# A change to a kernel

A Trainium2 kernel in raw Bass. Each change is traced through the code before it is run; then its result is given, and at the end why.

## The inputs

From the reference program:

~~~python
kernel_name = 'mk_gnn_resnorm_d4_gnn_r32_79ebe5'
~~~

The reference program's inputs, by name, type and shape:

~~~text
x: float32 [256, 768]
src: int32 [4352]
dst: int32 [4352]
L0_gnn_W1: float32 [768, 6144]
L0_gnn_a_src1: float32 [8, 768]
L0_gnn_a_dst1: float32 [8, 768]
L0_gnn_b1: float32 [6144]
L0_gnn_W2: float32 [6144, 768]
L0_gnn_a_src2: float32 [1, 768]
L0_gnn_a_dst2: float32 [1, 768]
L0_gnn_b2: float32 [768]
L1_gnn_W: float32 [768, 768]
L1_gnn_b: float32 [768]
L2_gnn_W1: float32 [768, 2048]
L2_gnn_att_src1: float32 [4, 512]
L2_gnn_att_dst1: float32 [4, 512]
L2_gnn_b1: float32 [2048]
L2_gnn_W2: float32 [2048, 768]
L2_gnn_att_src2: float32 [1, 768]
L2_gnn_att_dst2: float32 [1, 768]
L2_gnn_b2: float32 [768]
L3_gnn_W: float32 [64, 64]
L3_gnn_attn_l: float32 [1, 12, 64]
L3_gnn_attn_r: float32 [1, 12, 64]
L3_gnn_W_res: float32 [64, 64]
~~~

## The kernel

This version passes the check below. Parts that the changes do not touch are left out, as marked.

~~~python
from contextlib import ExitStack
import concourse.bass as bass
from concourse import mybir
F32 = mybir.dt.float32
F32R = mybir.dt.float32r
BF16 = mybir.dt.bfloat16
I32 = mybir.dt.int32
ALU = mybir.AluOpType
ACT = mybir.ActivationFunctionType
P = 128
BANK = 512
NEG_SLOPE = 0.2
ATT_EPS = 1e-16
LN_EPS = 1e-5
MASKED = -1e30
class GatLayer:
    def __init__(self, heads, width, att, head, pair, w1, w2, w2_used, w1_k, w2_k):
        self.heads, self.width = heads, width
        self.att, self.head, self.pair = att, head, pair
        self.w1, self.w2, self.w2_used = w1, w2, w2_used
        self.w1_k, self.w2_k = w1_k, w2_k
        self.blocks = width // P
        self.pairs = self.blocks // 2
def gnn_kernel(nc, x, src, dst,
# ... lines 25 to 28 left out
    N, D = x.shape
    T = N // P
    KD = D // P
    XP = KD // 2
    EC = src.shape[0] // P
    H0, C0 = l0_as1.shape
    H2, C2 = l2_as1.shape
    H3, C3 = l3_al.shape[1], l3_al.shape[2]
    assert T == 2 and KD % 2 == 0 and C0 == D and H3 * C3 == D and 2 * C3 == P and EC % 2 == 0
    KU = KD // 2
    UNIT = KU * D
    RING = T * D // N
    LEAD = EC % RING + RING
    LATE = 3 * RING
# ... lines 43 to 45 left out
    HEAD_PIECES = {D: [(0, BANK), (BANK, D - BANK)], C2: [(0, C2)]}
    HEAD_AT = {D: 0, C2: BANK}
    ACC_PIECES = [[(0, BANK), (BANK, D - BANK)], [(0, D - BANK), (D - BANK, BANK)]]
    with ExitStack() as ctx:
        def sb(name, shape, dt=F32):
            return ctx.enter_context(nc.sbuf_tensor(name, shape, dt))
        def sem(name):
            return ctx.enter_context(nc.semaphore(name))
        w_raw = sb("w_raw", [P, 4, UNIT])
        w_hi = sb("w_hi", [P, 4, UNIT], F32R)
        w_lo = sb("w_lo", [P, 4, UNIT], F32R)
        x_nat = sb("x_nat", [P, T, D])
# ... lines 58 to 64 left out
        z_pos = sb("z_pos", [P, 2, N])
        z_hi = sb("z_hi", [P, KD, N], F32R)
        z_lo = sb("z_lo", [P, KD, N], F32R)
        att_vec = sb("att_vec", [P, 2, D])
        product = sb("product", [P, 2, D], BF16)
        count = sb("count", [P, T, N])
        absent = sb("absent", [P, T, N])
        count_loop = sb("count_loop", [P, T, N])
        absent_loop = sb("absent_loop", [P, T, N])
        conv_t = sb("conv_t", [P, T, N])
        score_src = sb("score_src", [P, T])
        score_dst = sb("score_dst", [P, T])
        score_diag = sb("score_diag", [P, T, P])
        logit = sb("logit", [P, T, N])
        top = sb("top", [P, T])
        neg_top = sb("neg_top", [P, T])
        neg_max = sb("neg_max", [P, T])
        expd = sb("expd", [P, T, N])
        attn = sb("attn", [P, T, N])
        denom = sb("denom", [P, T])
        rdenom = sb("rdenom", [P, T])
        at_hi = sb("at_hi", [P, T, N], F32R)
        at_lo = sb("at_lo", [P, T, N], F32R)
        at_f32 = z_pos[:, :, :]
        NB = L0.heads * L0.blocks + L2.heads * L2.blocks
        bias_col = sb("bias_col", [P, 3, NB])
        bias_now = sb("bias_now", [P, 3, L0.blocks])
        y = z[:, :, :].rearrange("p k n -> p (k n)").rearrange("p (t d) -> p t d", t=T)
        stats = sb("stats", [P, T, 2, 6])
        mean_var = sb("mean_var", [P, T, 2])
        var_eps = sb("var_eps", [P, T])
        rstd = sb("rstd", [P, T])
        minus_half = sb("minus_half", [P, T])
        ident = sb("ident", [P, P])
        ones = sb("ones", [P, P])
        zeros = sb("zeros", [P, P], F32R)
        iota_i = sb("iota_i", [P, N], I32)
        iota_b = sb("iota_b", [P, N], BF16)
        edge_i = sb("edge_i", [P, 2, EC], I32)
        edge_f = sb("edge_f", [P, 2, EC])
        degree = sb("degree", [P, T])
        dinv = sb("dinv", [P, T])
        w3 = sb("w3", [P, P])
        w3res = sb("w3res", [P, P])
        attn3_t = sb("attn3_t", [P, 2 * H3])
        w3_att = sb("w3_att", [P, KD, 4])
        onehot = h_raw[:, :, :].rearrange("p t d -> p (t d)").bitcast(BF16)[:, 0:RING * 2 * N]\
            .rearrange("p (c e n) -> p c e n", c=RING, e=2)
        padded = z[:, :, :].rearrange("p k n -> p (k n)")[:, 0:5 * P].rearrange("p (a n) -> p a n", a=5)
        HG = H3 // 2
        KC = P + 4
        whole = w_raw[:, :, :].rearrange("p a n -> p (a n)")
        taken = [0]
        def cut(size):
            taken[0] += size
            return whole[:, taken[0] - size:taken[0]]
        xt3 = cut(KD * N).rearrange("p (k n) -> p k n", k=KD)
        w3_wide = cut(KD * KC).rearrange("p (k n) -> p k n", k=KD)
        ft3 = cut(T * H3 * (C3 + 1)).rearrange("p (t h c) -> p t h c", t=T, h=H3)
        count_t = cut(T * N).rearrange("p (t n) -> p t n", t=T)
        exp3 = cut(2 * 2 * T * N).rearrange("p (b e t n) -> p b e t n", b=2, e=2, t=T)
        weight3 = cut(2 * T * N).rearrange("p (b t n) -> p b t n", b=2, t=T)
        discard3 = z[:, :, :].rearrange("p k n -> p (k n)").bitcast(BF16).rearrange("p (j n) -> p j n", n=N)
        sel3 = w_hi[0:2 * H3, 0, 0:H3 * P].rearrange("p (h n) -> p h n", h=H3)
        src_rows = w_hi[0:2 * H3, 1, 0:N]
        dst_rows = w_hi[0:2 * H3, 1, N:3 * N]
        src_parts = w_hi[:, 1, 3 * N:3 * N + T * 2 * H3].rearrange("p (t a h) -> p t a h", t=T, a=2)
        dst_parts = w_hi[:, 2, 0:T * 4 * H3].rearrange("p (t r a h) -> p t r a h", t=T, r=2, a=2)
        sel_col = sb("sel_col", [P, H3])
        score3 = sb("score3", [P, T, 2, H3])
        fifth3 = sb("fifth3", [P, T, 2, H3])
        top3 = sb("top3", [P, T, H3])
        neg_top3 = sb("neg_top3", [P, T, H3])
        neg_max3 = sb("neg_max3", [P, T, H3])
        shift3 = sb("shift3", [P, T, 2, H3])
        denom3 = sb("denom3", [P, T, H3])
        rdenom3 = sb("rdenom3", [P, T, H3])
        heads_ps = ctx.enter_context(nc.psum_tensor("heads_ps", [P, 4 * BANK], F32))
        acc_ps = ctx.enter_context(nc.psum_tensor("acc_ps", [P, 3 * BANK], F32))
        misc_ps = ctx.enter_context(nc.psum_tensor("misc_ps", [P, BANK], F32))
        AGG_BANK = [0, 2, 3]
        WARM_HEAD, WARM_SCORES, WARM_SOFTMAX, WARM_NORM, WARM_SHIFTS, WARM_EXPS = 10, 15, 14, 14, 20, 12
# ... lines 147 to 170 left out
        w3_scored = sem("w3_scored")
        w3_ready = sem("w3_ready")
        bias_now_ready = sem("bias_now_ready")
        xt_turned = sem("xt_turned")
        xt_hi_ready = sem("xt_hi_ready")
        xt_lo_ready = sem("xt_lo_ready")
        h_done = sem("h_done")
        w2_used = sem("w2_used")
        h_copied = sem("h_copied")
        h_hi_ready = sem("h_hi_ready")
        h_lo_ready = sem("h_lo_ready")
        scores_ready = sem("scores_ready")
        diag_ready = sem("diag_ready")
        scores_spread = sem("scores_spread")
        logit_masked = sem("logit_masked")
        logit_summed = sem("logit_summed")
        logit_ready = sem("logit_ready")
        exp_ready = sem("exp_ready")
        exp_counted = sem("exp_counted")
        rdenom_ready = sem("rdenom_ready")
        attn_ready = sem("attn_ready")
        attn_turned = sem("attn_turned")
        at_hi_ready = sem("at_hi_ready")
        at_lo_ready = sem("at_lo_ready")
        at_f32_ready = sem("at_f32_ready")
# ... lines 196 to 208 left out
        xb_ready = sem("xb_ready")
        w3_widened = sem("w3_widened")
        count_turned = sem("count_turned")
        count_t_ready = sem("count_t_ready")
        sel_col_ready = sem("sel_col_ready")
        sel_ready = sem("sel_ready")
        xt3_ready = sem("xt3_ready")
        ft3_done = sem("ft3_done")
        ft3_ready = sem("ft3_ready")
        res3_done = sem("res3_done")
        res3_ready = sem("res3_ready")
        score3_ready = sem("score3_ready")
        src_split = sem("src_split")
        src_turned = sem("src_turned")
        src_rows_ready = sem("src_rows_ready")
        src_spread = sem("src_spread")
        masked3 = sem("masked3")
        neg_top3_ready = sem("neg_top3_ready")
        neg_max3_ready = sem("neg_max3_ready")
        shift3_ready = sem("shift3_ready")
        dst_split = sem("dst_split")
        dst_turned = sem("dst_turned")
        dst_rows_ready = sem("dst_rows_ready")
        dst_spread = sem("dst_spread")
        exp3_ready = sem("exp3_ready")
        exp3_maxed = sem("exp3_maxed")
        weight3_ready = sem("weight3_ready")
# ... lines 236 to 241 left out
        block = ctx.enter_context(nc.Block())
        def pair_ps(ps, p):
            return ps[:, p * BANK:(p + 1) * BANK].rearrange("p (c n) -> p c n", c=2)
        def src_bank(p):
            return pair_ps(misc_ps, 0) if p == 0 else pair_ps(acc_ps, p % 3)
        def wide_ps(t, g):
            o = (2 * t + g) * BANK
            return heads_ps[:, o:o + KD // 2 * KC].rearrange("p (k n) -> p k n", k=KD // 2)
        def features_ps(t, g):
            return wide_ps(t, g)[:, :, 0:P].rearrange("p k (c n) -> p k c n", c=2)
        def sums_ps(t, g):
            o = (2 * t + g) * BANK
            return heads_ps[:, o:o + HG * (C3 + 1)].rearrange("p (h n) -> p h n", h=HG)
        def spread(row, rows=P):
            return row.rearrange("(a n) -> a n", a=1).broadcast_to([rows, row.shape[0]])
        def add_residuals(engine, g):
            cols = slice(g * HG * C3, (g + 1) * HG * C3)
            for t in range(T):
                engine.wait_ge(scaled3, g * T + t + 1)
                engine.tensor_tensor(y[:, t, cols], y[:, t, cols], xb[:, t, cols], ALU.add)\
                    .then_inc(summed3[g], 1)
        @block.sync
        def _(sp):
            def load_first(L, w1, i):
                w = w1.rearrange("(k p) n -> p k n", p=P)
                for j in range(2):
                    if not (L is L0 and isinstance(i, int) and i == 0):
                        sp.wait_ge(split_lo[j], i + L.w1)
                    sp.dma_start(
                        w_raw[:, j, 0:L.w1_k * L.width].rearrange("p (k n) -> p k n", k=L.w1_k),
                        w[:, j * L.w1_k:(j + 1) * L.w1_k, bass.ds(i * L.width, L.width)],
                    ).then_inc(raw_landed[j], 16)
            def load_second(L, w2, i):
                w = w2.rearrange("(k p) n -> p k n", p=P)
                for j in range(2):
                    if not (L is L0 and isinstance(i, int) and i == 0):
                        sp.wait_ge(split_lo[2 + j], i + L.w2)
                    sp.dma_start(
                        w_raw[:, 2 + j, 0:L.w2_k * D].rearrange("p (k n) -> p k n", k=L.w2_k),
                        w[:, bass.ds(i * L.blocks + j * L.w2_k, L.w2_k), :],
                    ).then_inc(raw_landed[2 + j], 16)
            def load_vectors(L, a_src, a_dst, i):
                width = a_src.shape[1]
                if not (L is L0 and isinstance(i, int) and i == 0):
                    sp.wait_ge(scores_ready, i * 2 * T + 2 * T * L.att)
                for e, a in enumerate((a_src, a_dst)):
                    row = a[bass.ds(i, 1), :] if a.shape[0] > 1 else a[0:1, :]
                    sp.dma_start(att_vec[:, e, 0:width], row.broadcast_to([P, width]))\
                        .then_inc(vec_landed, 16)
            def load_vectors2(L, a_src, a_dst):
                sp.wait_ge(scores_ready, 2 * T * (L.att + L.heads))
                for e, a in enumerate((a_src, a_dst)):
                    sp.dma_start(att_vec[:, e, :], a[0:1, :].broadcast_to([P, D])).then_inc(vec_landed, 16)
            def load_bias(l, b):
                if l:
                    sp.wait_ge(y_ready, 2 * T * l)
                for t in range(T):
                    sp.dma_start(xb[:, t, :], spread(b)).then_inc(bias_landed, 16)
# ... lines 300 to 346 left out
        def _(act):
            act.dma_start(edge_i[:, 1, :], src.rearrange("(p c) -> p c", p=P)).then_inc(edges_landed, 16)
            def split_slot(j, use, size):
                act.wait_ge(raw_landed[j], 16 * use + 16)
                act.activation(w_hi[:, j, 0:size], w_raw[:, j, 0:size], ACT.Copy).then_inc(split_hi[j], 1)
            def first_slots(L, i):
                for j in range(2):
                    if not (L is L0 and isinstance(i, int) and i == 0):
                        act.wait_ge(h_done, T * (L.head + i))
                    split_slot(j, i + L.w1, L.w1_k * L.width)
            def second_slot(L, i, j):
                if L is L2 and isinstance(i, int) and i == 0:
                    act.wait_ge(out_done, 2 * T * 2)
                elif not (isinstance(i, int) and i == 0):
                    act.wait_ge(w2_used, i * 2 + (L.w2_used - 2 + j + 1))
                split_slot(2 + j, i + L.w2, L.w2_k * D)
            def xt_high(e):
                for p in range(XP):
                    act.wait_ge(xt_turned, XP * e + p + 1)
                    act.activation(xt_hi[:, 2 * p:2 * p + 2, :], pair_ps(acc_ps, p), ACT.Copy)\
                        .then_inc(xt_hi_ready, 1)
            def exps(a):
                act.wait_ge(logit_ready, 2 * a + 2)
                for d in range(T):
                    act.activation(expd[:, d, :], logit[:, d, :], ACT.Exp, bias=neg_max[:, d:d + 1])\
                        .then_inc(exp_ready, 1)
            def copy_h(L, i, t):
                first = L is L0 and isinstance(i, int) and i == 0
                act.wait_ge(h_done, (i + L.head) * T + t + 1)
                if t == 0 and not first:
                    act.wait_ge(h_lo_ready, i + L.head)
                if t == 0 and first:
                    act.wait_ge(onehot_used, EC)
                at = HEAD_AT[L.width] + 2 * t * BANK
                act.activation(h_raw[:, t, 0:L.width], heads_ps[:, at:at + L.width], ACT.Copy)\
                    .then_inc(h_copied, 1)
# ... lines 383 to 404 left out
                def elu_half(p):
                    g = i * L.pairs + (L.pair + p)
                    act.wait_ge(agg_done, g + 1)
                    if not first:
                        act.wait_ge(z_lo_ready, i * L.pairs + (L.pair + p + 1 - L.pairs))
                    for c in range(2):
                        k = 2 * p + c
                        act.activation(z[:, k, :], pair_ps(heads_ps, AGG_BANK[p])[:, c, :], ACT.Exp,
                                       bias=bias_now[:, 0, k:k + 1]).then_inc(elu_exp, 1)
                def z_high(p):
                    act.wait_ge(z_ready, i * L.pairs + (L.pair + p + 1))
                    act.activation(z_hi[:, 2 * p:2 * p + 2, :], z[:, 2 * p:2 * p + 2, :], ACT.Copy)\
                        .then_inc(z_hi_ready, 1)
# ... lines 418 to 424 left out
            def copy_conv():
                act.wait_ge(conv_turned, 1)
                act.wait_ge(dinv_ready, 1)
                for s in range(T):
                    act.activation(conv_t[:, s, :], pair_ps(misc_ps, 0)[:, s, :], ACT.Copy,
                                   scale=dinv[:, s:s + 1]).then_inc(conv_ready, 1)
            def second_attention(L, next_slots):
# ... lines 432 to 437 left out
                act.wait_ge(h_lo_ready, L.head + L.heads)
                act.wait_ge(scores_ready, 2 * T * (a + 1))
                for t in range(T):
                    act.activation(h_raw[:, t, :], acc_ps[:, t * D:(t + 1) * D], ACT.Copy)\
                        .then_inc(h_copied, 1)
                exps(a)
                act.wait_ge(attn_turned, a + 1)
                act.activation(at_f32.rearrange("p s n -> p (s n)"), misc_ps[:, :], ACT.Copy)\
                    .then_inc(at_f32_ready, 1)
            xt_high(0)
# ... lines 448 to 454 left out
            xt_high(2)
            head(L2, 0, (L2, 1))
            with act.Fori(1, L2.heads - 1) as i:
                head(L2, i, (L2, i + 1))
            head(L2, L2.heads - 1, None)
            second_attention(L2, [])
            act.wait_ge(count_turned, 1)
            act.activation(count_t[:, :, :].rearrange("p t n -> p (t n)"), misc_ps[:, :], ACT.Copy)\
                .then_inc(count_t_ready, 1)
            for p in range(XP):
                act.wait_ge(xt_turned, XP * 3 + p + 1)
                act.activation(xt3[:, 2 * p:2 * p + 2, :], pair_ps(acc_ps, p), ACT.Copy).then_inc(xt3_ready, 1)
            act.wait_ge(src_turned, 1)
            act.activation(src_rows, misc_ps[0:2 * H3, 0:N], ACT.Copy).then_inc(src_rows_ready, 1)
            for t in range(T):
                for g in range(2):
                    act.activation(ft3[:, t, g * HG:(g + 1) * HG, 0:C3], features_ps(t, g), ACT.Copy)\
                        .then_inc(ft3_ready, 1)
            act.wait_ge(res3_done, 1)
            for t in range(T):
                act.activation(xb[:, t, :], heads_ps[:, 2 * t * BANK:2 * t * BANK + D], ACT.Copy)\
                    .then_inc(res3_ready, 1)
            act.wait_ge(dst_turned, 1)
            act.activation(dst_rows, misc_ps[0:2 * H3, :], ACT.Copy).then_inc(dst_rows_ready, 1)
            for h in range(H3):
                act.wait_ge(dst_spread, h + 1)
                if h >= 2:
                    act.wait_ge(exp3_maxed, h - 1)
                for s in range(T):
                    for e, by_src in enumerate((score3, fifth3)):
                        ins = act.activation(exp3[:, h % 2, e, s, :], pair_ps(acc_ps, h % 3)[:, e, :], ACT.Exp,
                                             bias=by_src[:, s, 0, h:h + 1])
                ins.then_inc(exp3_ready, 1)
        @block.gpsimd
        def _(pool):
            pool.memset(z[:, :, :], 0.0).then_inc(padded_zeroed, 1)
            pool.iota(iota_i[:, :], pattern=[[1, N]], base=0, channel_multiplier=0).then_inc(iota_ready, 1)
            pool.memset(ident[:, :], 0.0).then_inc(consts_zeroed, 1)
            pool.memset(ones[:, :], 1.0)
            pool.memset(zeros[:, :].bitcast(F32), 0.0)
            pool.memset(w3[:, :], 0.0)
            pool.memset(w3res[:, :], 0.0)
            pool.memset(w3_att[:, :, :], 0.0)
            pool.memset(minus_half[:, :], -0.5)
            pool.wait_ge(consts_zeroed, 1)
            pool.affine_select(out=ident[:, :], in_=ident[:, :], compare_op=ALU.not_equal, fill=1.0,
                               base=0, pattern=[[-1, P]], channel_multiplier=1).then_inc(consts_ready, 1)
            def low_slot(j, use, size):
                pool.wait_ge(split_hi[j], use + 1)
                pool.tensor_tensor(w_lo[:, j, 0:size], w_raw[:, j, 0:size], w_hi[:, j, 0:size].bitcast(F32),
                                   ALU.subtract).then_inc(split_lo[j], 1)
            def head(L, i, next_first):
                last = isinstance(i, int) and i == L.heads - 1
# ... lines 508 to 514 left out
                for p in range(L.pairs):
                    pool.wait_ge(z_hi_ready, i * L.pairs + (L.pair + p + 1))
                    ks = slice(2 * p, 2 * p + 2)
                    pool.tensor_tensor(z_lo[:, ks, :], z[:, ks, :], z_hi[:, ks, :].bitcast(F32),
                                       ALU.subtract).then_inc(z_lo_ready, 1)
                if not last:
                    low_slot(3, i + L.w2, L.w2_k * D)
                elif next_first is not None:
                    Ln, n = next_first
                    low_slot(1, n + Ln.w1, Ln.w1_k * Ln.width)
            def rstd_of(l):
                for t in range(T):
                    pool.wait_ge(var_ready, T * l + t + 1)
                    pool.tensor_scalar(var_eps[:, t:t + 1], mean_var[:, t, 1:2], LN_EPS, None, ALU.add)\
                        .then_inc(eps_added, 1)
                    pool.wait_ge(eps_added, T * l + t + 1)
                    pool.tensor_tensor(rstd[:, t:t + 1], var_eps[:, t:t + 1], minus_half[:, t:t + 1], ALU.pow)\
                        .then_inc(rstd_ready, 1)
            def add_bias(l):
                pool.wait_ge(bias_landed, 16 * T * (l + 1))
                for t in range(T):
                    if l:
                        pool.wait_ge(x_ready, T * (l - 1) + t + 1)
                    pool.tensor_tensor(xb[:, t, :], xb[:, t, :], x_nat[:, t, :], ALU.add)\
                        .then_inc(xb_ready, 1)
# ... lines 540 to 560 left out
            pool.memset(ft3[:, :, :, C3:C3 + 1], 1.0)
            pool.tensor_tensor(sel_col[0:2 * H3, :], ident[0:2 * H3, 0:H3], ident[0:2 * H3, H3:2 * H3], ALU.add)\
                .then_inc(sel_col_ready, 1)
            pool.wait_ge(sel_col_ready, 1)
            pool.tensor_copy(sel3, sel_col[0:2 * H3, :].rearrange("p (h a) -> p h a", a=1)
                             .broadcast_to([2 * H3, H3, P])).then_inc(sel_ready, 1)
            rstd_of(2)
            pool.wait_ge(res3_ready, T)
# ... lines 569 to 571 left out
        def _(dve):
            def low_slot(j, use, size):
                dve.wait_ge(split_hi[j], use + 1)
                dve.tensor_tensor(w_lo[:, j, 0:size], w_raw[:, j, 0:size], w_hi[:, j, 0:size].bitcast(F32),
                                  ALU.subtract).then_inc(split_lo[j], 1)
            def xt_low(e):
                for p in range(XP):
                    dve.wait_ge(xt_hi_ready, XP * e + p + 1)
                    ks = slice(2 * p, 2 * p + 2)
                    dve.tensor_tensor(xt_lo[:, ks, :], pair_ps(acc_ps, p), xt_hi[:, ks, :].bitcast(F32),
                                      ALU.subtract).then_inc(xt_lo_ready, 1)
            def attention(a, width, masks, tile_of, tile_ready, value, meanwhile):
                counts, missing = masks
                dve.wait_ge(vec_landed, a * 32 + 32)
                for t in range(T):
                    dve.wait_ge(tile_ready, value + t)
                    for e, score in enumerate((score_src, score_dst)):
                        if t:
                            dve.wait_ge(scores_ready, a * 2 * T + e + 1)
                        dve.tensor_tensor_reduce(product[:, e, 0:width], tile_of(t),
                                                 att_vec[:, e, 0:width], 1.0, 0.0, ALU.mult, ALU.add,
                                                 score[:, t:t + 1]).then_inc(scores_ready, 1)
                dve.wait_ge(scores_ready, a * 2 * T + 2 * T)
                for t in range(T):
                    ins = dve.tensor_scalar(score_diag[:, t, :], ident[:, :], score_src[:, t:t + 1], None, ALU.mult)
                ins.then_inc(diag_ready, 1)
                meanwhile()
                for d in range(T):
                    ins = dve.tensor_tensor_reduce(logit[:, d, :], misc_ps[:, 0:N], missing[:, d, :], 1.0, -3e38,
                                                   ALU.add, ALU.max, top[:, d:d + 1])
                ins.then_inc(logit_masked, 1)
                dve.wait_ge(logit_masked, a + 1)
                dve.scalar_tensor_tensor(neg_top[:, :], top[:, :], -1.0, score_dst[:, :], ALU.mult, ALU.subtract)
                for d in range(T):
                    ins = dve.tensor_scalar(logit[:, d, :], logit[:, d, :], score_dst[:, d:d + 1], None, ALU.add)
                ins.then_inc(logit_summed, 1)
                dve.wait_ge(logit_summed, a + 1)
                dve.scalar_tensor_tensor(neg_max[:, :], neg_top[:, :], NEG_SLOPE, neg_top[:, :], ALU.mult, ALU.min)\
                    .then_inc(logit_ready, 1)
                dve.scalar_tensor_tensor(logit[:, :, :], logit[:, :, :], NEG_SLOPE, logit[:, :, :], ALU.mult, ALU.max)\
                    .then_inc(logit_ready, 1)
                for d in range(T):
                    dve.wait_ge(exp_ready, a * T + d + 1)
                    ins = dve.tensor_tensor_reduce(attn[:, d, :], expd[:, d, :], counts[:, d, :], 1.0, ATT_EPS,
                                                   ALU.mult, ALU.add, denom[:, d:d + 1])
                ins.then_inc(exp_counted, 1)
                dve.wait_ge(exp_counted, a + 1)
                dve.reciprocal(rdenom[:, :], denom[:, :]).then_inc(rdenom_ready, 1)
            def collect_w3():
                dve.wait_ge(w3_scored, 1)
                for c in range(2):
                    q = slice(c * C3, (c + 1) * C3)
                    scored = acc_ps[q, BANK + 2 * P:BANK + 2 * P + 2 * H3].rearrange("p (e k c) -> p k e c", e=2, c=2)
                    ins = dve.tensor_copy(w3_att[q, :, c:c + 3:2], scored[:, :, :, c])
                ins.then_inc(w3_ready, 1)
            def head(L, i, masks, next_first):
# ... lines 628 to 633 left out
                def low_h():
                    for t in range(T):
                        dve.wait_ge(h_hi_ready, (i + L.head) * T + t + 1)
                        if t == T - 1:
                            dve.wait_ge(scores_spread, a + 1)
                        ins = dve.tensor_tensor(h_lo[:, t, 0:L.width], h_raw[:, t, 0:L.width],
                                                h_hi[:, t, 0:L.width].bitcast(F32), ALU.subtract)
                    ins.then_inc(h_lo_ready, 1)
                def await_spread():
                    if first:
                        collect_w3()
                    dve.wait_ge(scores_spread, a + 1)
                attention(a, L.width, masks, lambda t: h_raw[:, t, 0:L.width], h_copied, a * T + 1,
                          await_spread if late else low_h)
# ... lines 648 to 682 left out
            def sum_piece(t, c, ins):
                sums[0] += 1
                ins.then_inc(y_ready, 1)
                dve.wait_ge(y_ready, sums[0])
                dve.bn_stats(stats[:, t, c, :], y[:, t, c * (D // 2):(c + 1) * (D // 2)]).then_inc(stats_ready, 1)
            def variance(l, t):
                dve.wait_ge(stats_ready, sums[0])
                dve.bn_aggr(mean_var[:, t, :], stats[:, t, :, :].rearrange("p c s -> p (c s)"))\
                    .then_inc(var_ready, 1)
            def normalise(l):
                for t in range(T):
                    dve.wait_ge(rstd_ready, T * l + t + 1)
                    dve.tensor_scalar(x_nat[:, t, :], y[:, t, :], mean_var[:, t, 0:1], rstd[:, t:t + 1],
                                      ALU.subtract, ALU.mult).then_inc(x_ready, 1)
            def layer_norm(l, piece):
                for t in range(T):
                    for c, (at, size) in enumerate(HEAD_PIECES[D]):
                        dve.wait_ge(out_done, 2 * (T * l + t) + c + 1)
                        sum_piece(t, c, piece(t, slice(at, at + size), heads_ps[:, 2 * t * BANK + at:
                                                                                2 * t * BANK + at + size]))
                    variance(l, t)
                normalise(l)
            def second_attention(L, l, masks):
                attention(L.att + L.heads, D, masks, lambda t: acc_ps[:, t * D:(t + 1) * D],
                          w2_used, L.w2_used + 2 * L.heads - 1,
                          lambda: dve.wait_ge(scores_spread, L.att + L.heads + 1))
                if L is L0:
                    low_slot(2, H0, UNIT)
                dve.wait_ge(rdenom_ready, L.att + L.heads + 1)
                dve.wait_ge(xb_ready, T * (l + 1))
                layer_norm(l, lambda t, q, ps: dve.scalar_tensor_tensor(
                    y[:, t, q], ps, rdenom[:, t:t + 1], xb[:, t, q], ALU.mult, ALU.add))
# ... lines 715 to 719 left out
            def onehots(c, b):
                for e in range(2):
                    ins = dve.tensor_scalar(onehot[:, b, e, :], iota_b[:, :], edge_f[:, e, bass.ds(c, 1)], None,
                                            ALU.is_equal)
                ins.then_inc(onehot_ready, 1)
# ... lines 725 to 753 left out
            dve.wait_ge(onehot_used, EC)
            dve.tensor_copy(count[:, :, :].rearrange("p t n -> p (t n)"), misc_ps[:, :]).then_inc(count_ready, 1)
            dve.wait_ge(count_ready, 1)
            dve.wait_ge(consts_ready, 1)
            dve.tensor_scalar(absent[:, :, :], count[:, :, :], 0.0, MASKED, ALU.is_equal, ALU.mult)
            def add_loops():
                dve.tensor_copy(count_loop[:, :, :], count[:, :, :]).then_inc(count_ready, 1)
                dve.wait_ge(count_ready, 2)
                for t in range(T):
                    diagonal = count_loop[:, t, t * P:(t + 1) * P]
                    ins = dve.tensor_tensor(diagonal, diagonal, ident[:, :], ALU.add)
                ins.then_inc(count_ready, 1)
                dve.wait_ge(count_ready, 3)
                dve.tensor_reduce(degree[:, :], count_loop[:, :, :], mybir.AxisListType.X, ALU.add)\
                    .then_inc(degree_ready, 1)
                dve.tensor_scalar(absent_loop[:, :, :], count_loop[:, :, :], 0.0, MASKED, ALU.is_equal, ALU.mult)
                dve.wait_ge(dinv_ready, 1)
                for t in range(T):
                    ins = dve.tensor_scalar(attn[:, t, :], count_loop[:, t, :], dinv[:, t:t + 1], None, ALU.mult)
                ins.then_inc(conv_scaled, 1)
            plain, looped = (count, absent), (count_loop, absent_loop)
# ... lines 775 to 781 left out
            dve.wait_ge(xb_ready, T * 2)
            layer_norm(1, lambda t, q, ps: dve.tensor_tensor(y[:, t, q], ps, xb[:, t, q], ALU.add))
            xt_low(2)
            head(L2, 0, looped, (L2, 1))
            with dve.Fori(1, L2.heads - 1) as i:
                head(L2, i, looped, (L2, i + 1))
            head(L2, L2.heads - 1, looped, None)
            second_attention(L2, 2, looped)
            for t in range(T):
                dve.wait_ge(ft3_done, t + 1)
                for g in range(2):
                    scored = wide_ps(t, g)[:, :, P:KC].rearrange("p k (e c) -> p e k c", e=2)
                    ins = dve.tensor_copy(score3[:, t, :, g * HG:(g + 1) * HG]
                                          .rearrange("p e (k c) -> p e k c", c=2), scored)
            ins.then_inc(score3_ready, 1)
            dve.wait_ge(score3_ready, 1)
            dve.tensor_copy(src_parts[:, :, 0, :], score3[:, :, 0, :]).then_inc(src_split, 1)
            dve.tensor_scalar(fifth3[:, :, :, :], score3[:, :, :, :], NEG_SLOPE, None, ALU.mult)\
                .then_inc(score3_ready, 1)
            dve.wait_ge(src_split, 1)
            dve.tensor_tensor(src_parts[:, :, 1, :], score3[:, :, 0, :], src_parts[:, :, 0, :].bitcast(F32),
                              ALU.subtract).then_inc(src_split, 1)
            for p in range(H3 // 2):
                dve.wait_ge(src_spread, p + 1)
                if p >= 3:
                    dve.wait_ge(masked3, p - 2)
                ps = src_bank(p)
                for c in range(2):
                    for d in range(T):
                        ins = dve.tensor_tensor_reduce(discard3[:, (4 * p + 2 * c + d) % 12, :], ps[:, c, :],
                                                       absent[:, d, :], 1.0, -3e38, ALU.add, ALU.max,
                                                       top3[:, d, 2 * p + c:2 * p + c + 1])
                ins.then_inc(masked3, 1)
            dve.wait_ge(masked3, H3 // 2)
            dve.scalar_tensor_tensor(neg_top3[:, :, :], top3[:, :, :], -1.0, score3[:, :, 1, :], ALU.mult, ALU.subtract)\
                .then_inc(neg_top3_ready, 1)
            dve.wait_ge(neg_top3_ready, 1)
            dve.scalar_tensor_tensor(neg_max3[:, :, :], neg_top3[:, :, :], NEG_SLOPE, neg_top3[:, :, :],
                                     ALU.mult, ALU.min).then_inc(neg_max3_ready, 1)
            dve.wait_ge(neg_max3_ready, 1)
            dve.tensor_tensor(shift3[:, :, 0, :], score3[:, :, 1, :], neg_max3[:, :, :], ALU.add)
            dve.tensor_tensor(shift3[:, :, 1, :], fifth3[:, :, 1, :], neg_max3[:, :, :], ALU.add)\
                .then_inc(shift3_ready, 1)
# ... lines 825 to 827 left out
            dve.tensor_tensor(dst_parts[:, :, :, 1, :], shift3[:, :, :, :], dst_parts[:, :, :, 0, :].bitcast(F32),
                              ALU.subtract).then_inc(dst_split, 1)
            def invert3(g):
                dve.wait_ge(agg3_done, HG * (g + 1))
                hs = slice(g * HG, (g + 1) * HG)
                for t in range(T):
                    ins = dve.tensor_scalar(denom3[:, t, hs], sums_ps(t, g)[:, :, C3], ATT_EPS, None, ALU.max)
                ins.then_inc(denom3_ready, 1)
                dve.wait_ge(denom3_ready, g + 1)
                dve.reciprocal(rdenom3[:, :, hs], denom3[:, :, hs]).then_inc(rdenom3_ready, 1)
            def scale3(g, t):
                dve.wait_ge(rdenom3_ready, g + 1)
                inverse = rdenom3[:, t, g * HG:(g + 1) * HG].rearrange("p (h a) -> p h a", a=1)\
                    .broadcast_to([P, HG, C3])
                dve.tensor_tensor(y[:, t, g * HG * C3:(g + 1) * HG * C3].rearrange("p (h c) -> p h c", h=HG),
                                  sums_ps(t, g)[:, :, 0:C3], inverse, ALU.mult).then_inc(scaled3, 1)
            dve.wait_ge(count_t_ready, 1)
            for h in range(H3):
# ... lines 846 to 852 left out
                dve.scalar_tensor_tensor(weight3[:, b, :, :], weight3[:, b, :, :], 1.0, count_t[:, :, :],
                                         ALU.min, ALU.mult).then_inc(weight3_ready, 1)
                if h == HG + 2:
                    invert3(0)
                if h >= HG + 3 and h < HG + 3 + T:
                    scale3(0, h - HG - 3)
            def rectified(t, g):
                dve.wait_ge(summed3[g], t + 1)
                q = slice(g * HG * C3, (g + 1) * HG * C3)
                sum_piece(t, g, dve.scalar_tensor_tensor(y[:, t, q], y[:, t, q], 0.0, x_nat[:, t, q],
                                                         ALU.max, ALU.add))
# ... lines 864 to 874 left out
        def _(pe):
            def product_d(slots, width, use, per_slot, tiles=range(T), turns=None):
                for t in tiles:
                    for k in range(KD):
# ... lines 879 to 895 left out
            def product_z_last(L):
                i = L.heads - 1
                for k in range(L.blocks):
# ... lines 899 to 904 left out
                    for t in range(T):
                        for w_part in (w_hi, w_lo):
                            for at, size in ACC_PIECES[t]:
                                pe.matmul(acc_ps[:, t * D + at:t * D + at + size],
                                          z_hi[:, k, t * P:(t + 1) * P], w_part[:, j, o + at:o + at + size],
                                          start=False, stop=False, skip_group_check=True)
                for t in range(T):
                    for at, size in ACC_PIECES[t]:
                        for k in range(L.blocks):
# ... lines 914 to 917 left out
                            ins = pe.matmul(acc_ps[:, t * D + at:t * D + at + size],
                                            z_lo[:, k, t * P:(t + 1) * P], w_hi[:, j, o + at:o + at + size],
                                            start=False, stop=False, skip_group_check=True)
                        if (t, at) in ((1, 0), (1, D - BANK)):
                            ins.then_inc(w2_used, 1)
            def product_z(L, i, ks):
                for z_part, w_parts, ready in ((z_hi, (w_hi, w_lo), z_hi_ready), (z_lo, (w_hi,), z_lo_ready)):
                    for k in ks:
                        j = 2 + k // L.w2_k
                        o = (k % L.w2_k) * D
                        if k % 2 == 0:
                            pe.wait_ge(ready, i * L.pairs + (L.pair + k // 2 + 1))
                        if k % L.w2_k == 0 and z_part is z_hi:
                            pe.wait_ge(split_lo[j], i + (L.w2 + 1))
                        for t in range(T):
                            for w_part in w_parts:
                                for at, size in ACC_PIECES[t]:
                                    ins = pe.matmul(acc_ps[:, t * D + at:t * D + at + size],
                                                    z_part[:, k, t * P:(t + 1) * P],
                                                    w_part[:, j, o + at:o + at + size],
                                                    start=False, stop=False, skip_group_check=True)
                        if k % L.w2_k == L.w2_k - 1 and z_part is z_lo:
                            ins.then_inc(w2_used, 1)
            def spread_scores(a):
                pe.wait_ge(diag_ready, a + 1)
                pe.matmul(misc_ps[:, 0:N], ones[:, :], score_diag[:, :, :].rearrange("p t n -> p (t n)"),
                          start=True, stop=True).then_inc(scores_spread, 1)
            def turn_attention(a, ready, value):
                pe.wait_ge(ready, value)
                for s in range(T):
                    for d in range(T):
                        o = s * N + d * P
                        ins = pe.transpose(misc_ps[:, o:o + P], attn[:, d, s * P:(s + 1) * P], ident[:, :])
                ins.then_inc(attn_turned, 1)
            def turn_padded():
                pe.wait_ge(padded_landed, 16 * 8)
                for n in range(5):
                    ins = pe.transpose(acc_ps[:, n * P:(n + 1) * P], padded[:, n, :], ident[:, :])
                ins.then_inc(padded_turned, 1)
            def score_w3():
                pe.wait_ge(padded_copied, 1)
                pe.matmul(acc_ps[:, BANK + 2 * P:BANK + 2 * P + 2 * H3], padded[:, 2, :], attn3_t[:, :],
                          start=True, stop=True).then_inc(w3_scored, 1)
            def turn_conv():
                pe.wait_ge(conv_scaled, 1)
                for s in range(T):
                    for d in range(T):
                        o = s * N + d * P
                        ins = pe.transpose(misc_ps[:, o:o + P], attn[:, d, s * P:(s + 1) * P], ident[:, :])
                ins.then_inc(conv_turned, 1)
            def count_chunk(b, start, stop):
                for t in range(T):
                    ins = pe.matmul(misc_ps[:, t * N:(t + 1) * N], onehot[:, b, 0, t * P:(t + 1) * P],
                                    onehot[:, b, 1, :], start=start and t == 0, stop=stop and t == T - 1,
                                    skip_group_check=True)
                ins.then_inc(onehot_used, 1)
            def keep_warm(ps, count):
                for _ in range(count):
                    pe.matmul(ps, zeros[:, :], xt_hi[:, 0:2, :].rearrange("p k n -> p (k n)"),
                              start=True, stop=True)
            def head(L, i):
                a = i + L.att
# ... lines 980 to 1044 left out
            def clear_sums():
                for b in range(3):
                    pe.matmul(acc_ps[:, b * BANK:(b + 1) * BANK], zeros[:, :],
                              xt_hi[:, 0:2, :].rearrange("p k n -> p (k n)"), start=True, stop=False,
                              skip_group_check=True)
# ... lines 1050 to 1068 left out
            def turn_x(ready, values):
                for t in range(T):
                    pe.wait_ge(ready, values[t])
                    for p in range(XP):
                        for c in range(2):
                            k = 2 * p + c
                            ins = pe.transpose(pair_ps(acc_ps, p)[:, c, t * P:(t + 1) * P],
                                               x_nat[:, t, k * P:(k + 1) * P], ident[:, :])
                        if t == T - 1:
                            ins.then_inc(xt_turned, 1)
# ... lines 1079 to 1103 left out
            for t, tile_done, ins in product_d(2, D, H0, KU, turns=1):
                if tile_done:
                    ins.then_inc(out_done, 2)
            keep_warm(misc_ps[:, :], WARM_NORM)
            turn_x(x_ready, [T * 1 + t + 1 for t in range(T)])
            head(L2, 0)
# ... lines 1110 to 1114 left out
            for s in range(T):
                for d in range(T):
                    o = s * N + d * P
                    ins = pe.transpose(misc_ps[:, o:o + P], count[:, d, s * P:(s + 1) * P], ident[:, :])
            ins.then_inc(count_turned, 1)
            keep_warm(acc_ps[:, 0:BANK], WARM_NORM)
            turn_x(x_ready, [T * 2 + t + 1 for t in range(T)])
            pe.wait_ge(w3_widened, 1)
            for t in range(T):
                for k in range(KD):
                    if t == 0 and k % 2 == 0:
                        pe.wait_ge(xt3_ready, k // 2 + 1)
                    ins = pe.matmul(wide_ps(t, k // (KD // 2))[:, k % (KD // 2), :],
                                    xt3[:, k, t * P:(t + 1) * P], w3_wide[:, k, :], start=True, stop=True)
                ins.then_inc(ft3_done, 1)
            pe.wait_ge(src_split, 2)
            pe.wait_ge(count_t_ready, 1)
            for t in range(T):
                ins = pe.transpose(misc_ps[0:2 * H3, t * P:(t + 1) * P],
                                   src_parts[:, t, :, :].bitcast(F32).rearrange("p a h -> p (a h)"), ident[:, :])
            ins.then_inc(src_turned, 1)
            pe.wait_ge(sel_ready, 1)
            pe.wait_ge(src_rows_ready, 1)
            for p in range(H3 // 2):
                if p == 4:
                    pe.wait_ge(ft3_ready, T * 2)
                    for t in range(T):
                        for k in range(KD):
                            o = 2 * t * BANK + k * P
                            ins = pe.matmul(heads_ps[:, o:o + P], xt3[:, k, t * P:(t + 1) * P], w3res[:, :],
                                            start=True, stop=True)
                    ins.then_inc(res3_done, 1)
                if p >= 4:
                    pe.wait_ge(masked3, p - 2)
                for c in range(2):
                    ins = pe.matmul(src_bank(p)[:, c, :], sel3[:, 2 * p + c, :], src_rows, start=True, stop=True)
                ins.then_inc(src_spread, 1)
            keep_warm(misc_ps[:, :], WARM_SHIFTS)
            pe.wait_ge(dst_split, 2)
            for r in range(2):
                for t in range(T):
                    o = r * N + t * P
                    ins = pe.transpose(misc_ps[0:2 * H3, o:o + P],
                                       dst_parts[:, t, r, :, :].bitcast(F32).rearrange("p a h -> p (a h)"), ident[:, :])
            ins.then_inc(dst_turned, 1)
            pe.wait_ge(dst_rows_ready, 1)
            pe.wait_ge(res3_ready, T)
            pe.wait_ge(masked3, H3 // 2)
            def spread3(h):
                if h >= 3:
                    pe.wait_ge(exp3_ready, h - 2)
                pe.matmul(acc_ps[:, h % 3 * BANK:(h % 3 + 1) * BANK], sel3[:, h, :], dst_rows,
                          start=True, stop=True).then_inc(dst_spread, 1)
            def aggregate3(h):
                pe.wait_ge(weight3_ready, h + 1)
                for t in range(T):
                    for s in range(T):
                        ins = pe.matmul(sums_ps(t, h // HG)[:, h % HG, :], weight3[:, h % 2, s, t * P:(t + 1) * P],
                                        ft3[:, s, h, :], start=(s == 0), stop=(s == T - 1))
                ins.then_inc(agg3_done, 1)
            for h in range(H3 + 3):
                if h < H3:
                    spread3(h)
                if h == 2:
                    keep_warm(misc_ps[:, :], WARM_EXPS)
                if h >= 3:
                    aggregate3(h - 3)
                    if h < H3:
                        keep_warm(misc_ps[:, :], WARM_HEAD3)
_INS = ["x", "src", "dst",
        "L0_gnn_W1", "L0_gnn_a_src1", "L0_gnn_a_dst1", "L0_gnn_b1",
# ... lines 1186 to 1190 left out
def kernel(**inputs):
# ... lines 1192 to 1196 left out
    for name in _INS:
        a = np.ascontiguousarray(inputs[name])
        arrays[f"in_{name}"] = a
        args.append(nc.dram_tensor(f"in_{name}", a.shape, mybir.dt.from_np(a.dtype), kind="ExternalInput").ap())
    out = nc.dram_tensor("out", inputs["x"].shape, F32, kind="ExternalOutput").ap()
# ... lines 1202 to 1204 left out
~~~

## The check

Each version is built for the chip and then run in the instruction-level simulator with its race detector on. The run must end, and the outputs must be finite and agree with the reference within bounds. A version can fail by a data race, a semaphore race, a deadlock, NaN or inf, wrong values, a read of memory that it has not written, or a refusal by the build. The simulator fills memory that was never written with NaN and refuses most reads of bytes that still belong to an earlier tile.

## Change 1, to the kernel above

~~~diff
--- before.py
+++ after.py
@@ -74,7 +74,6 @@
         conv_t = sb("conv_t", [P, T, N])
         score_src = sb("score_src", [P, T])
         score_dst = sb("score_dst", [P, T])
-        score_diag = sb("score_diag", [P, T, P])
         logit = sb("logit", [P, T, N])
         top = sb("top", [P, T])
         neg_top = sb("neg_top", [P, T])
@@ -96,7 +95,6 @@
         rstd = sb("rstd", [P, T])
         minus_half = sb("minus_half", [P, T])
         ident = sb("ident", [P, P])
-        ones = sb("ones", [P, P])
         zeros = sb("zeros", [P, P], F32R)
         iota_i = sb("iota_i", [P, N], I32)
         iota_b = sb("iota_b", [P, N], BF16)
@@ -126,9 +124,7 @@
         weight3 = cut(2 * T * N).rearrange("p (b t n) -> p b t n", b=2, t=T)
         discard3 = z[:, :, :].rearrange("p k n -> p (k n)").bitcast(BF16).rearrange("p (j n) -> p j n", n=N)
         sel3 = w_hi[0:2 * H3, 0, 0:H3 * P].rearrange("p (h n) -> p h n", h=H3)
-        src_rows = w_hi[0:2 * H3, 1, 0:N]
-        dst_rows = w_hi[0:2 * H3, 1, N:3 * N]
-        src_parts = w_hi[:, 1, 3 * N:3 * N + T * 2 * H3].rearrange("p (t a h) -> p t a h", t=T, a=2)
+        dst_rows = w_hi[0:2 * H3, 1, 0:2 * N]
         dst_parts = w_hi[:, 2, 0:T * 4 * H3].rearrange("p (t r a h) -> p t r a h", t=T, r=2, a=2)
         sel_col = sb("sel_col", [P, H3])
         score3 = sb("score3", [P, T, 2, H3])
@@ -180,7 +176,6 @@
         h_hi_ready = sem("h_hi_ready")
         h_lo_ready = sem("h_lo_ready")
         scores_ready = sem("scores_ready")
-        diag_ready = sem("diag_ready")
         scores_spread = sem("scores_spread")
         logit_masked = sem("logit_masked")
         logit_summed = sem("logit_summed")
@@ -218,9 +213,6 @@
         res3_done = sem("res3_done")
         res3_ready = sem("res3_ready")
         score3_ready = sem("score3_ready")
-        src_split = sem("src_split")
-        src_turned = sem("src_turned")
-        src_rows_ready = sem("src_rows_ready")
         src_spread = sem("src_spread")
         masked3 = sem("masked3")
         neg_top3_ready = sem("neg_top3_ready")
@@ -464,8 +456,7 @@
             for p in range(XP):
                 act.wait_ge(xt_turned, XP * 3 + p + 1)
                 act.activation(xt3[:, 2 * p:2 * p + 2, :], pair_ps(acc_ps, p), ACT.Copy).then_inc(xt3_ready, 1)
-            act.wait_ge(src_turned, 1)
-            act.activation(src_rows, misc_ps[0:2 * H3, 0:N], ACT.Copy).then_inc(src_rows_ready, 1)
+            act.wait_ge(score3_ready, 1)
             for t in range(T):
                 for g in range(2):
                     act.activation(ft3[:, t, g * HG:(g + 1) * HG, 0:C3], features_ps(t, g), ACT.Copy)\
@@ -490,7 +481,6 @@
             pool.memset(z[:, :, :], 0.0).then_inc(padded_zeroed, 1)
             pool.iota(iota_i[:, :], pattern=[[1, N]], base=0, channel_multiplier=0).then_inc(iota_ready, 1)
             pool.memset(ident[:, :], 0.0).then_inc(consts_zeroed, 1)
-            pool.memset(ones[:, :], 1.0)
             pool.memset(zeros[:, :].bitcast(F32), 0.0)
             pool.memset(w3[:, :], 0.0)
             pool.memset(w3res[:, :], 0.0)
@@ -591,10 +581,6 @@
                         dve.tensor_tensor_reduce(product[:, e, 0:width], tile_of(t),
                                                  att_vec[:, e, 0:width], 1.0, 0.0, ALU.mult, ALU.add,
                                                  score[:, t:t + 1]).then_inc(scores_ready, 1)
-                dve.wait_ge(scores_ready, a * 2 * T + 2 * T)
-                for t in range(T):
-                    ins = dve.tensor_scalar(score_diag[:, t, :], ident[:, :], score_src[:, t:t + 1], None, ALU.mult)
-                ins.then_inc(diag_ready, 1)
                 meanwhile()
                 for d in range(T):
                     ins = dve.tensor_tensor_reduce(logit[:, d, :], misc_ps[:, 0:N], missing[:, d, :], 1.0, -3e38,
@@ -795,12 +781,8 @@
                                           .rearrange("p e (k c) -> p e k c", c=2), scored)
             ins.then_inc(score3_ready, 1)
             dve.wait_ge(score3_ready, 1)
-            dve.tensor_copy(src_parts[:, :, 0, :], score3[:, :, 0, :]).then_inc(src_split, 1)
             dve.tensor_scalar(fifth3[:, :, :, :], score3[:, :, :, :], NEG_SLOPE, None, ALU.mult)\
                 .then_inc(score3_ready, 1)
-            dve.wait_ge(src_split, 1)
-            dve.tensor_tensor(src_parts[:, :, 1, :], score3[:, :, 0, :], src_parts[:, :, 0, :].bitcast(F32),
-                              ALU.subtract).then_inc(src_split, 1)
             for p in range(H3 // 2):
                 dve.wait_ge(src_spread, p + 1)
                 if p >= 3:
@@ -938,10 +920,13 @@
                                                     start=False, stop=False, skip_group_check=True)
                         if k % L.w2_k == L.w2_k - 1 and z_part is z_lo:
                             ins.then_inc(w2_used, 1)
+            def spread_column(ps, column):
+                return pe.matmul(ps, column.broadcast_to([P, P]), ident[:, :], start=True, stop=True)
             def spread_scores(a):
-                pe.wait_ge(diag_ready, a + 1)
-                pe.matmul(misc_ps[:, 0:N], ones[:, :], score_diag[:, :, :].rearrange("p t n -> p (t n)"),
-                          start=True, stop=True).then_inc(scores_spread, 1)
+                pe.wait_ge(scores_ready, a * 2 * T + 2 * T)
+                for t in range(T):
+                    ins = spread_column(misc_ps[:, t * P:(t + 1) * P], score_src[:, t:t + 1])
+                ins.then_inc(scores_spread, 1)
             def turn_attention(a, ready, value):
                 pe.wait_ge(ready, value)
                 for s in range(T):
@@ -1127,14 +1112,8 @@
                     ins = pe.matmul(wide_ps(t, k // (KD // 2))[:, k % (KD // 2), :],
                                     xt3[:, k, t * P:(t + 1) * P], w3_wide[:, k, :], start=True, stop=True)
                 ins.then_inc(ft3_done, 1)
-            pe.wait_ge(src_split, 2)
+            pe.wait_ge(score3_ready, 1)
             pe.wait_ge(count_t_ready, 1)
-            for t in range(T):
-                ins = pe.transpose(misc_ps[0:2 * H3, t * P:(t + 1) * P],
-                                   src_parts[:, t, :, :].bitcast(F32).rearrange("p a h -> p (a h)"), ident[:, :])
-            ins.then_inc(src_turned, 1)
-            pe.wait_ge(sel_ready, 1)
-            pe.wait_ge(src_rows_ready, 1)
             for p in range(H3 // 2):
                 if p == 4:
                     pe.wait_ge(ft3_ready, T * 2)
@@ -1147,7 +1126,9 @@
                 if p >= 4:
                     pe.wait_ge(masked3, p - 2)
                 for c in range(2):
-                    ins = pe.matmul(src_bank(p)[:, c, :], sel3[:, 2 * p + c, :], src_rows, start=True, stop=True)
+                    h = 2 * p + c
+                    for t in range(T):
+                        ins = spread_column(src_bank(p)[:, c, t * P:(t + 1) * P], score3[:, t, 0, h:h + 1])
                 ins.then_inc(src_spread, 1)
             keep_warm(misc_ps[:, :], WARM_SHIFTS)
             pe.wait_ge(dst_split, 2)
@@ -1158,6 +1139,7 @@
                                        dst_parts[:, t, r, :, :].bitcast(F32).rearrange("p a h -> p (a h)"), ident[:, :])
             ins.then_inc(dst_turned, 1)
             pe.wait_ge(dst_rows_ready, 1)
+            pe.wait_ge(sel_ready, 1)
             pe.wait_ge(res3_ready, T)
             pe.wait_ge(masked3, H3 // 2)
             def spread3(h):
~~~

### Trace

1. Hunks, in order.
   - Drops the buffers score_diag and ones.
   - Drops the views src_rows and src_parts, and moves dst_rows in w_hi slot 1 from N:3N to 0:2N.
   - Drops the semaphores diag_ready, src_split, src_turned and src_rows_ready.
   - ACT: the src_rows copy goes, and a score3_ready wait stands before the ft3 copies.
   - Pool: the ones memset goes.
   - DVE attention: the scores_ready wait and the diag writes go.
   - DVE tail: both src_parts writes go.
   - PE: new spread_column; spread_scores waits on scores_ready and writes misc_ps in two halves.
   - PE tail: waits score3_ready, the src transposes go, src_bank is filled from score3 columns, and sel_ready is awaited before spread3.

2. Sizes. T == 2 gives N = 256. The ACC_PIECES and the three acc banks fit D = 768: T*D = 1536, KD = 6, XP = 3, UNIT = 2304. "2 * C3 == P" gives C3 = 64, H3 = 12, HG = 6. The p loop runs 0 to 5.

3. Does "pe.matmul(ps, column.broadcast_to([P, P]), ident[:, :], start=True, stop=True)" compute the old values? The Trainium skill's TensorE page gives lhsT.T @ rhs. Here out[m, n] = sum over k of col[k]*ident[k, n] = col[n] for every m. The old ones/score_diag product gave the same. Tokens t*P..t*P+127 land in columns t*P onward, the same layout.

4. Operand legality. score_src[:, t:t+1] and score3[:, t, 0, h:h+1] are [P, 1], partition on dim 0, free step 0 over 128. Both operands are plain F32, as ones and score_diag were, so types match. The output is 128 fp32 columns within one bank. Broadcasting a size-1 trailing dim is also how "inverse" is made. The Trainium skill does not forbid a zero step on a stationary operand; its one column-step limit belongs to fast weight load, which fp32 does not use, and its range includes 0.

5. Two start=True groups share a bank: t = 0 writes columns 0-127 and t = 1 columns 128-255. Could the second wipe the first? The Trainium skill's PSUM page says first_mm clears bits, not data, and each group is one finished matmul. Nothing accumulates afterwards, so the first half stands. The four writes per src_bank are alike.

6. scores_ready values. DVE adds 4 per attention: a = 0 ends at 4, a = 1 at 8, a general a at 4a+4. PE waits "a * 2 * T + 2 * T" = 4a+4. Can attention a+1 raise it first? Before DVE leaves attention a it waits scores_spread a+1, in low_h at t = T-1, in await_spread, or in the second_attention lambda. That increment follows PE's wait, so the wait can only be met by attention a's own increments.

7. Overwrite of score_src while PE reads it: DVE writes it next in attention a+1, after that same scores_spread wait, whose increment sits on the t = 1 matmul. The Trainium skill says matmuls complete in program order, so both column reads are over.

8. The removed DVE wait also guarded score_dst and product. neg_top reads score_dst after scores_spread a+1 and logit_masked a+1. The first follows PE's wait for all four score writes, so the same-engine read is ordered by semaphores. product's rewrite in the next attention is ordered by the same path.

9. misc_ps bank reuse. diag_ready was raised by a DVE instruction immediately after the score reductions. scores_ready now comes from the last reduction, with no misc_ps reader between the two. Earlier DVE reads of misc_ps lie ahead of it in the strict FIFO either way. The call sites in PE head are left out; the order there is untouched by the diff.

10. ident on PE: Pool writes it and raises consts_ready, and DVE waits "consts_ready, 1" before absent and so before any attention. scores_ready carries that to PE. Without the ones memset, consts_zeroed still rides the ident memset and consts_ready the affine_select. The only printed reader of ones is gone.

11. Tail, score3. DVE copies four pieces after ft3_done and raises score3_ready on the last, then raises it to 2 with fifth3. PE and ACT wait for 1. Both increments come from one engine in order, the second after DVE's own wait for 1, so meeting 1 always means score3 is written.

12. ACT ft3 copies read heads_ps banks that DVE also reads for score3. Formerly src_turned kept them apart. Now "act.wait_ge(score3_ready, 1)" does: DVE's reads end before it, and it implies ft3_done. At p == 4, PE waits ft3_ready 4 before overwriting heads_ps.

13. PE p loop by hand.
   - p = 0 writes misc_ps; its last reader is ACT's count_t copy, covered by "count_t_ready, 1".
   - p = 1, 2, 3 write acc banks 1, 2, 0; ACT's xt3 reads of those three banks are covered by xt3_ready 3, awaited at k = 4 of the t = 0 pass.
   - p = 4 writes bank 1 after masked3 2; p = 5 writes bank 2 after masked3 3.
   - Each src_spread rides the last of four matmuls, so DVE's read of the bank follows all of them. keep_warm on misc_ps comes after masked3 reached 3, so DVE's p = 0 read is done.

14. Does losing src_split leave fifth3 unordered? shift3 reads it on DVE after "masked3, H3 // 2", raised by later DVE instructions in the FIFO, and then after neg_top3 and neg_max3 waits. ACT reads it as a bias after dst_spread, downstream of dst_split. No gap remains. score3 itself is not rewritten after the copies, so PE's reads meet no later writer.

15. sel_ready moved. sel3 is now first read by spread3(0), and "pe.wait_ge(sel_ready, 1)" precedes it. Pool's ones column of ft3 is issued ahead of sel_col and its copy, so aggregate3 still lies behind it.

16. dst_rows at 0:512 of slot 1, within 2304: the only other late tenants there, src_rows and src_parts, are gone. ACT writes it after dst_turned, a PE increment behind every earlier weight matmul of slot 1, and PE reads it after dst_rows_ready. dst_parts stays in slot 2.

17. Cycle check: ACT awaits score3_ready (DVE after ft3_done); PE at p = 4 awaits ft3_ready (ACT) and masked3 2 (DVE, needing src_spread 2, already raised). Everything moves forward. The ACT and PE waits on removed semaphores went together with their increments in the printed lines.

18. Precision: column values pass through one fp32 product with 1.0 and zeros, replacing the two-part F32R split with a plain fp32 path that spread_scores already used. Nothing infinite enters, since masks are added later.

19. Weighing: no fault found. The riskiest new access is PE's direct read of score_src, which the next attention rewrites; DVE's wait on scores_spread a+1 closes it. The leftover doubt is the builder's view of a zero-step stationary operand and the unseen lines. The forecast is a pass.

Verdict before the run: it passes the check (chance of passing: 91 in 100).

### Result

The version passed the check.

## Why change 1 passed

A near version failed with a data race:

~~~text
PsumBankConflict: PSUM bank conflict (core 0): PE WRITE(heads_ps) and the earlier Activation READ(heads_ps) both use PSUM bank 0, partitions 0-31, and nothing orders them: the earlier instruction is Activation instruction #257 and engine PE is only synchronized with Activation instructions through #254.
Prior Instruction I-607 : ACT Activation out=[dt.float32@w_raw_set+2328:[[9216, 128], [65, 6], [1, 64]]] in=[dt.float32@heads_ps_set:[[2048, 128], [132, 3], [1, 128]], 0, 1, 0] func=ActivationFunctionType.Copy  update:S[ft3_ready]++1
[cut]
~~~

From that version to this one:

~~~diff
--- before.py
+++ after.py
@@ -457,4 +457,5 @@
                 act.wait_ge(xt_turned, XP * 3 + p + 1)
                 act.activation(xt3[:, 2 * p:2 * p + 2, :], pair_ps(acc_ps, p), ACT.Copy).then_inc(xt3_ready, 1)
+            act.wait_ge(score3_ready, 1)
             for t in range(T):
                 for g in range(2):
~~~

The break was easiest at ACT's ft3 copies. `features_ps(t, g)` reads heads_ps, which PE fills with the w3_wide products, and the copy loop has no wait of its own. Before the change, `act.wait_ge(src_turned, 1)` stood above it. PE raised src_turned after waiting for src_split, which DVE raised after its `ft3_done` waits. The change removes that chain and puts `act.wait_ge(score3_ready, 1)` there. DVE raises score3_ready on its last score copy, after waiting for `ft3_done` 1 and 2, so every product matmul has finished and DVE's own reads of those banks are over.

The near version lacks only that wait. Its message names ACT #257, a copy of three 128-column blocks from heads_ps offset 0, so t = 0, g = 0 in bank 0. PE is synchronized with ACT only through #254. That fits the first xt3 copy, with #257 the first ft3 copy, so the PE write is likely the product at k = 0 or 1, after `xt3_ready` 1. ACT read the bank before PE had filled it.

The deciding rule is from the message: two engines on one PSUM bank and partitions need an order. The Trainium skill's PSUM page agrees, calling such a collision a hardware error. The chip was not run.

The trace in hindsight. Step 12 decided it: it quotes the added wait, notes that it "implies ft3_done", and names src_turned as the earlier protector. It frames the danger chiefly as ACT against DVE, whereas the near run shows PE's products against ACT; the ft3_done clause covers that pair too. Step 19 ranked the score_src read as riskiest, which was sound but is not the place the near run broke. Step 9 rested on head's call sites, which are left out. The pass settles the builder doubt in steps 4 and 19 over a zero-step stationary operand, for the build and simulator only.

To carry over. When a change removes a producer chain, list every later instruction on the waiting engine that relied on its wait, and check that the replacement semaphore still implies that the PSUM writer has finished, not just that another reader has.
